# A change to a kernel

A Trainium2 kernel in raw Bass. Each change is traced through the code before it is run; then its result is given, and at the end why.

## The inputs

From the reference program:

~~~python
kernel_name = 'mk_xattn_seq_d4_seqx_r8_398f2a'
~~~

The reference program's inputs, by name, type and shape:

~~~text
x: float32 [16, 128, 256]
ctx_2048: float32 [16, 128, 256]
mask_1x1xSxS2_fc1: float32 [1, 1, 128, 128]
mask_Bx1xSxS2_ff1: float32 [16, 1, 128, 128]
L0_xattn_ln1_s: float32 [256]
L0_xattn_ln1_b: float32 [256]
L0_xattn_w_qkv: float32 [256, 768]
L0_xattn_b_qkv: float32 [768]
L0_xattn_w_ao: float32 [256, 256]
L0_xattn_b_ao: float32 [256]
L0_xattn_ln2_s: float32 [256]
L0_xattn_ln2_b: float32 [256]
L0_xattn_w_q: float32 [256, 256]
L0_xattn_b_q: float32 [256]
L0_xattn_w_kv: float32 [256, 512]
L0_xattn_b_kv: float32 [512]
L0_xattn_w_co: float32 [256, 256]
L0_xattn_b_co: float32 [256]
L0_xattn_ln3_s: float32 [256]
L0_xattn_ln3_b: float32 [256]
L0_xattn_w1: float32 [256, 1024]
L0_xattn_b1: float32 [1024]
L0_xattn_w2: float32 [1024, 256]
L0_xattn_b2: float32 [256]
L1_xattn_ln1_scale: float32 [256]
L1_xattn_ln1_offset: float32 [256]
L1_xattn_wq1: float32 [256, 2048]
L1_xattn_bq1: float32 [2048]
L1_xattn_wk1: float32 [256, 2048]
L1_xattn_bk1: float32 [2048]
L1_xattn_wv1: float32 [256, 2048]
L1_xattn_bv1: float32 [2048]
L1_xattn_wo1: float32 [2048, 256]
L1_xattn_bo1: float32 [256]
L1_xattn_bias_k1: float32 [1, 1, 16, 128]
L1_xattn_bias_v1: float32 [1, 1, 16, 128]
L1_xattn_ln2_scale: float32 [256]
L1_xattn_ln2_offset: float32 [256]
L1_xattn_wq2: float32 [256, 2048]
L1_xattn_bq2: float32 [2048]
L1_xattn_wk2: float32 [256, 2048]
L1_xattn_bk2: float32 [2048]
L1_xattn_wv2: float32 [256, 2048]
L1_xattn_bv2: float32 [2048]
L1_xattn_wo2: float32 [2048, 256]
L1_xattn_bo2: float32 [256]
L1_xattn_bias_k2: float32 [1, 1, 16, 128]
L1_xattn_bias_v2: float32 [1, 1, 16, 128]
L1_xattn_ln_mlp_scale: float32 [256]
L1_xattn_ln_mlp_offset: float32 [256]
L1_xattn_w_fc1: float32 [256, 1024]
L1_xattn_b_fc1: float32 [1024]
L1_xattn_w_fc2: float32 [1024, 256]
L1_xattn_b_fc2: float32 [256]
L2_xattn_w_q: float32 [256, 256]
L2_xattn_w_k: float32 [256, 256]
L2_xattn_w_v: float32 [256, 256]
L2_xattn_w_o: float32 [256, 256]
L2_xattn_alpha: float32 []
L3_xattn_ln1_w: float32 [256]
L3_xattn_ln1_b: float32 [256]
L3_xattn_ln2_w: float32 [256]
L3_xattn_ln2_b: float32 [256]
L3_xattn_maa_x: float32 [256]
L3_xattn_maa_w1: float32 [256, 160]
L3_xattn_maa_w2: float32 [5, 32, 256]
L3_xattn_maa_stack: float32 [1, 5, 256]
L3_xattn_time_decay: float32 [256]
L3_xattn_td_w1: float32 [256, 64]
L3_xattn_td_w2: float32 [64, 256]
L3_xattn_u: float32 [32, 8, 1]
L3_xattn_Wr: float32 [256, 256]
L3_xattn_Wk: float32 [256, 256]
L3_xattn_Wv: float32 [256, 256]
L3_xattn_Wg: float32 [256, 256]
L3_xattn_Wo: float32 [256, 256]
L3_xattn_gn_w: float32 [256]
L3_xattn_gn_b: float32 [256]
L3_xattn_ffn_maa_k: float32 [256]
L3_xattn_ffn_maa_r: float32 [256]
L3_xattn_Wfk: float32 [256, 256]
L3_xattn_Wfr: float32 [256, 256]
L3_xattn_Wfv: float32 [256, 256]
~~~

## The kernel

This version passes the check below. Parts that the changes do not touch are left out, as marked.

~~~python
from contextlib import ExitStack
import numpy as np
import concourse.bass as bass
from concourse import mybir
ALU = mybir.AluOpType
ACT = mybir.ActivationFunctionType
F32 = mybir.dt.float32
F32R = mybir.dt.float32r
AX_X = mybir.AxisListType.X
P = 128
NB = 16
D = 256
KC = D // P
PAIR = 2
NP = NB // PAIR
TOK = NB * P
PT = PAIR * P
EPS = 1e-5
HG = 4
NHG = 4
DMA = 16
# ... lines 22 to 51 left out
WEIGHTS = {
# ... lines 53 to 73 left out
def wait(eng, sem, value):
    if isinstance(value, int) and value <= 0:
        return
    eng.wait_ge(sem, value)
# ... lines 78 to 87 left out
def over_steps(eng, body):
    def step(s):
        for par in range(2):
            body(s * 2 + par, par)
    step(0)
    with eng.Fori(1, NP // 2 - 1) as s:
        step(s)
    step(NP // 2 - 1)
# ... lines 96 to 101 left out
        self.cT = sb("ctx_t", [P, KC, TOK])
# ... lines 103 to 110 left out
        self.mv = sb("mean_var", [P, NB, 2])
        self.rstd = sb("rstd", [P, NB])
# ... lines 113 to 120 left out
        self.banks = ctx.enter_context(nc.psum_tensor("banks", [P, 8, 512], F32))
        self.bank = [self.banks[:, i, :] for i in range(8)]
    def col(self, name, k=0, n=1):
        at = COLUMN_AT[name] + k
        return self.cols[:, at:at + n]
# ... lines 126 to 135 left out
        _, _, at, rows, cols = next(w for w in WEIGHTS[stage] if w[0] == name)
# ... lines 137 to 142 left out
    def load_one(self, sp, stage, wanted=None):
        for name, dram, at, rows, cols in WEIGHTS.get(stage, []):
# ... lines 145 to 171 left out
        self.core, self.free = core, [list(r) for r in FREE[stage]]
# ... lines 173 to 181 left out
        before = [r[0] for r in self.free]
        full = self(name, shape)
        at = next(b for b, r in zip(before, self.free) if r[0] != b)
        before = [r[0] for r in self.free]
# ... lines 186 to 199 left out
        self.core, self.nc, self.prefix, self.all = core, core.nc, prefix, []
# ... lines 201 to 265 left out
def new_rows(core, dve, step, stat, p, update, update_ready, bias=None):
# ... lines 267 to 291 left out
def wide_attention(core, stage, n):
    nc = core.nc
    H, HD = 16, P
    NK = P + 1
    SCALE = float(HD) ** -0.5
# ... lines 297 to 299 left out
    bias_k, bias_v = pre + f"bias_k{n}", pre + f"bias_v{n}"
    with ExitStack() as ctx:
        sb = Space(core, stage)
        sem = Signals(core, ctx, f"w{n}_")
        wo = core.weight(stage, "wo")
# ... lines 305 to 307 left out
        xn = sb("xn", [P, PAIR, D])
        hT, (hT_hi, hT_lo) = sb.split(f"w{n}_hT", [P, KC, PT])
        kv_in, (kv_hi, kv_lo) = sb.split(f"w{n}_kv", [P, KC, PT])
        qT = sb("qT", [P, HG, PT])
        kT = sb("kT", [P, HG, PAIR, NK])
# ... lines 313 to 315 left out
        headT = sb("headT", [P, H, PT])
# ... lines 317 to 326 left out
        bank = core.bank
        LN = bank[7]
# ... lines 329 to 338 left out
        hn_ok, lt_ok, hT_ok = sem("hn_ok"), sem("lt_ok"), sem("hT_ok")
# ... lines 340 to 342 left out
        proj_ok, qk_ok, v_ok = sem("proj_ok"), sem("qk_ok"), sem("v_ok")
# ... lines 344 to 353 left out
            def body(p):
                wait(sp, proj_ok, p * (6 * NHG))
                sp.dma_start(kv_in[:, :, :], core.cT[:, :, bass.ts(p, PT)]).then_inc(kv_in_ok, DMA)
# ... lines 357 to 381 left out
            def body(p):
                if isinstance(p, int) and p == NP - 1:
                    return
                if isinstance(p, int) and p == 0:
                    weight_lo(2)
                    weight_lo(3)
                rows_lo(p + 1)
                context_lo(p + 1)
# ... lines 390 to 394 left out
        def _(pe):
            def ln_transpose(p):
                if not isinstance(p, int) or p > 1:
                    wait(pe, res_ok, (p - 1) * 2 - 1)
                pe.wait_ge(hn_ok, p * PAIR + PAIR)
                for k in range(KC):
                    for b in range(PAIR):
                        mm = pe.transpose(LN[:, k * PT + b * P:k * PT + (b + 1) * P], xn[:, b, k * P:(k + 1) * P], core.ident[:, :])
                mm.then_inc(lt_ok, 1)
# ... lines 404 to 432 left out
            def scores(u, g):
                pe.wait_ge(qk_ok, u * 4 + 4)
                for c, (_, tiles, _) in enumerate(CHUNKS):
                    wait(pe, exp_ok, (u - 1) * NCH + c + 1)
                    for j, (b, i) in enumerate(tiles):
                        mm = pe.matmul(score_tile(c, j), qT[:, i, b * P:(b + 1) * P], kT[:, i, b, :], start=True, stop=True)
                    mm.then_inc(score_ok, 1)
            def prob_transpose(u):
                for b in range(PAIR):
                    pe.wait_ge(prob_ok, u * NCH + 2 + b)
                    wait(pe, head_ok, u * 2 - 1 + b)
                    for i in range(HG):
                        mm = pe.transpose(bank[5 + b][:, i * P:(i + 1) * P], prob[:, b, i, 0:P], core.ident[:, :])
                    mm.then_inc(pt_ok, 1)
# ... lines 447 to 456 left out
            def own_transpose(p):
                pe.wait_ge(own_ok, (p + 1) * NHG)
                if isinstance(p, int) and p == NP - 1:
                    pe.wait_ge(hT_raw, NP)
# ... lines 461 to 474 left out
            def constants():
                pe.wait_ge(head_ok, 2 * (NHG - 1))
                core.wait_loaded(pe, stage, "wo")
# ... lines 478 to 514 left out
        def _(act):
            def layer_norm(p):
                act.wait_ge(lt_ok, p + 1)
                for k in range(KC):
                    done = act.activation(hT[:, k, :], LN[:, k * PT:(k + 1) * PT], ACT.Identity,
                                          scale=core.col(ln_s, k), bias=core.col(ln_b, k))
                done.then_inc(hT_raw, 1)
                act.wait_ge(hT_raw, p + 1)
                act.activation(hT_hi[:, :, :], hT, ACT.Copy).then_inc(hT_hi_ok, 1)
            def context_hi(p):
                act.wait_ge(kv_in_ok, p * DMA + DMA)
                act.activation(kv_hi[:, :, :], kv_in, ACT.Copy).then_inc(kv_hi_ok, 1)
# ... lines 527 to 530 left out
            def copy_v(u, par):
                for b in range(PAIR):
                    act.wait_ge(proj_ok, u * 6 + 5 + b)
                    act.activation(v[:, par, b, :], bank[b][:, :], ACT.Copy).then_inc(v_ok, 1)
            def body(p):
                last = isinstance(p, int) and p == NP - 1
                for g in range(NHG):
# ... lines 538 to 540 left out
                    for c, (_, tiles, _) in enumerate(CHUNKS):
                        act.wait_ge(shift_ok, u * NCH + c + 1)
                        for j, (b, i) in enumerate(tiles):
                            done = act.activation(prob[:, b, i, :], score_tile(c, j), ACT.Exp, scale=SCALE,
                                                  bias=shift[:, b, i:i + 1], accum_out=total[:, b, i:i + 1])
                        done.then_inc(exp_ok, 1)
# ... lines 547 to 565 left out
        def _(dve):
            def normalise(p):
                wait(dve, lt_ok, p)
                for b in range(PAIR):
                    i = p * PAIR + b
                    dve.tensor_scalar(xn[:, b, :], core.x[:, i, :], core.mv[:, i, 0:1], core.rstd[:, bass.ds(i, 1)],
                                      ALU.subtract, ALU.mult).then_inc(hn_ok, 1)
            def copy_qk(g, u, use):
                dve.wait_ge(proj_ok, u * 6 + 1 + use)
                h, bias = (use % 2) * 2, (bq, bk)[use // 2]
                if use < 2:
                    dve.tensor_tensor(qT[:, h:h + 2, :], bank[use % 2][:, :].rearrange("p (h t) -> p h t", h=2),
                                      core.col(bias, g * HG + h, 2)[:, :, None].to_broadcast([P, 2, PT]), ALU.add).then_inc(qk_ok, 1)
                else:
                    dve.tensor_copy(kT[:, h:h + 2, :, P], core.col(bias_k, g * HG + h, 2)[:, :, None].to_broadcast([P, 2, PAIR]))
                    dve.tensor_tensor(kT[:, h:h + 2, :, 0:P], bank[use % 2][:, :].rearrange("p (h b t) -> p h b t", h=2, b=PAIR),
                                      core.col(bias, g * HG + h, 2)[:, :, None, None].to_broadcast([P, 2, PAIR, P]), ALU.add).then_inc(qk_ok, 1)
            def row_max(u):
                wait(dve, own_ok, u)
                for c, (_, tiles, _) in enumerate(CHUNKS):
                    dve.wait_ge(score_ok, u * NCH + c + 1)
                    dve.tensor_reduce(of_chunk(top, c), bank[CHUNKS[c][0]][:, 0:len(tiles) * NK].rearrange("p (j k) -> p j k", k=NK), AX_X,
                                      ALU.max).then_inc(top_step, 1)
                    dve.wait_ge(top_step, u * NCH + c + 1)
                    dve.tensor_scalar(of_chunk(shift, c), of_chunk(top, c), -SCALE, None, ALU.mult).then_inc(shift_ok, 1)
            def scale_probs(u, c):
# ... lines 592 to 595 left out
                dve.tensor_tensor(of_chunk(prob, c), of_chunk(prob, c), of_chunk(inv, c)[:, :, None].to_broadcast([P, n, NK]),
# ... lines 597 to 600 left out
            def copy_heads(g, u):
                for half in range(2):
                    dve.wait_ge(pv_ok, u * 2 + 1 + half)
                    h = g * HG + half * 2
                    dve.tensor_copy(headT[:, h:h + 2, :], bank[5 + half][:, :].rearrange("p (h t) -> p h t", h=2)).then_inc(head_ok, 1)
# ... lines 606 to 608 left out
            def residual(p):
                new_rows(core, dve, res_ok, stat, p, LN[:, :].rearrange("p (b d) -> p b d", b=PAIR), out_ok, obias)
            def body(p):
                first = isinstance(p, int) and p == 0
                last = isinstance(p, int) and p == NP - 1
                for g in range(NHG):
# ... lines 615 to 617 left out
                    if g == 0 and not first:
                        copy_own(p - 1)
                    row_max(u)
# ... lines 621 to 631 left out
                    if g == 0 and not first:
                        residual(p - 1)
                    if g == 1 and not last:
                        normalise(p + 1)
                    if isinstance(u, int) and u == NHG - 1:
                        dve.wait_ge(const_ok, 2)
                        dve.tensor_copy(bvo[:, :], bank[5][0:H, 0:D]).then_inc(const_copied, 1)
                        dve.wait_ge(row_in, DMA)
                        dve.tensor_tensor(obias[:, :], bank[6][:, 0:D], obias[:, :], ALU.add).then_inc(const_copied, 1)
                    copy_heads(g, u)
            rstd_vector(core, dve, root, rstep)
            normalise(0)
# ... lines 644 to 647 left out
            dve.tensor_tensor(own_p[:, 0, :], core.col(bias_v, 0, H), core.col(bv, 0, H), ALU.subtract).then_inc(dv_step, 1)
# ... lines 649 to 654 left out
            copy_own(NP - 1)
            residual(NP - 1)
def narrow_attention(core, stage, kind):
    nc = core.nc
    H, HD = 16, 16
# ... lines 660 to 663 left out
    SCALE = 0.25
# ... lines 665 to 668 left out
    n_mask = 1 if self_attn else NB
    with ExitStack() as ctx:
        sb = Space(core, stage)
        sem = Signals(core, ctx, f"n{kind}_")
        if self_attn:
            wqkv = core.weight(stage, "w_qkv")
            parts = [wqkv[:, :, i * D:(i + 1) * D] for i in range(3)]
        else:
            wkv = core.weight(stage, "w_kv")
            parts = [core.weight(stage, "w_q"), wkv[:, :, 0:D], wkv[:, :, D:2 * D]]
        wo, out_row = core.weight(stage, "w_out"), core.weight(stage, "row")
        mask = sb("mask", [P, n_mask, P])
        less = sb("less", [P, n_mask, P])
        xn = sb("xn", [P, PAIR, D])
        hT = sb("hT", [P, 2, KC, PT])
        kv_in = hT if self_attn else sb("kv_in", [P, 2, KC, PT])
        qT = sb("qT", [P, 2, KC, PT])
        kT = sb("kT", [P, 2, KC, 2, PT])
        v = sb("v", [P, 2, PAIR, H // 2, 3, HD])
        ones = sb("ones", [P, 3, HD])
        prob = sb("prob", [P, 4, H, P])
        probT = sb("probT", [P, 2, TH, P])
        shift = sb("shift", [P, 4, H])
        over = sb("over", [P, KC, P])
        headT = sb("headT", [P, 2, KC, PT])
        x_row = sb("x_row", [P, PAIR, D])
# ... lines 695 to 700 stand in the diff
            bias_q, bias_k, bias_v = [(pre + "b_qkv", i * KC) for i in range(3)]
        else:
            bias_q, bias_k, bias_v = (pre + "b_q", 0), (pre + "b_kv", 0), (pre + "b_kv", KC)
        mask_in = sem("mask_in")
        root, rstep, less_ok, made = sem("root"), sem("rstep"), sem("less_ok"), sem("made")
        const_ok, row_ok = sem("const_ok"), sem("row_ok")
        normed, lnT_ok, hT_ok = sem("normed"), sem("lnT_ok"), sem("hT_ok")
        kv_loaded = [sem(f"kv_loaded{par}") for par in range(2)]
        q_done, k_done, v_done = sem("q_done"), sem("k_done"), sem("v_done")
        q_ok, k_ok, v_ok = sem("q_ok"), sem("k_ok"), sem("v_ok")
        scored, masked, lessed, top_ok, exp_ok = (sem(s) for s in ("scored", "masked", "lessed", "top_ok", "exp_ok"))
# ... lines 712 to 740 stand in the diff
            gp.memset(ones[:, :, :], 1.0).then_inc(made, 1)
            gp.wait_ge(made, 2)
            gp.memset(ones[:, 1, :], 0.0).then_inc(made, 1)
            gp.memset(half[:, :], 1.0).then_inc(made, 1)
            gp.wait_ge(made, 4)
            gp.tensor_tensor(half[:, 0:1], core.head_rows[:, 0:1], core.head_rows[:, 2:3], ALU.add).then_inc(made, 1)
            gp.wait_ge(made, 5)
            gp.tensor_tensor(half[:, 0:1], half[:, 0:1], core.head_rows[:, 4:5], ALU.add).then_inc(made, 1)
            gp.wait_ge(made, 6)
            gp.tensor_tensor(half[:, 0:1], half[:, 0:1], core.head_rows[:, 6:7], ALU.add).then_inc(made, 1)
            gp.wait_ge(made, 7)
            gp.tensor_tensor(half[:, 1:2], half[:, 1:2], half[:, 0:1], ALU.subtract).then_inc(made, 1)
# ... lines 753 to 787 stand in the diff
                mm.then_inc(lnT_ok, 1)
            def project_tile(to, part, tile, moving):
# ... lines 790 to 838 stand in the diff
                    if b == 0:
                        pe.wait_ge(v_ok, p + 1)
                for den in range(2):
                    at = den * KC * P + c * P
                    for e in range(2):
                        for j in range(NT):
                            of = ones[:, e:e + 2, :] if den else v[:, par, b, c * NT + j, e:e + 2, :]
# ... lines 846 to 861 stand in the diff
                for k in range(KC):
# ... lines 863 to 929 stand in the diff
                    h = g * 4 + i
# ... lines 931 to 973 stand in the diff
            def normalise(p):
# ... lines 975 to 1007 stand in the diff
                wait(dve, out_ok, p - 1)
                dve.tensor_tensor(headT[:, par, :, b * P:(b + 1) * P], CTX[:, 0:KC * P].rearrange("p (k t) -> p k t", k=KC),
                                  over[:, :, :], ALU.mult).then_inc(head_ok, 1)
# ... lines 1011 to 1059 stand in the diff
    with ExitStack() as ctx:
        sb = Space(core, stage)
        sem = Signals(core, ctx, f"m{stage}_")
        w1, w2, out_row = (core.weight(stage, w) for w in ("w1", "w2", "row"))
        (w1_hi, w1_lo), (w2_hi, w2_lo) = (
            (core.place_r(f"m{stage}_{w}_hi", hi_at, shape), core.place_r(f"m{stage}_{w}_lo", core.weight_at(stage, w), shape))
            for w, hi_at, shape in (("w1", LATE, [P, KC, 4 * D]), ("w2", LATE + KC * 4 * D, [P, NF, D])))
        xn = sb("xn", [P, PAIR, D])
        hT, (hT_hi, hT_lo) = sb.split(f"m{stage}_hT", [P, KC, PT])
        gT, (gT_hi, gT_lo) = sb.split(f"m{stage}_gT", [P, 2, NF, PT])
        w1_halves = [slice(h * (2 * D), (h + 1) * (2 * D)) for h in range(2)]
        bank = core.bank
        root, rstep = sem("root"), sem("rstep")
        hn_ok, lt_ok, hT_ok = sem("hn_ok"), sem("lt_ok"), sem("hT_ok")
        up_ok, gelu_ok, out_ok, res_ok, stat = sem("up_ok"), sem("gelu_ok"), sem("out_ok"), sem("res_ok"), sem("stat")
        w_hi_ok, w1_ok, w2_ok = sem("w_hi_ok"), sem("w1_ok"), sem("w2_ok")
        hT_raw, hT_hi_ok, g_hi_ok, g_ok = sem("hT_raw"), sem("hT_hi_ok"), sem("g_hi_ok"), sem("g_ok")
        block = ctx.enter_context(nc.Block())
        def within(p, ahead):
            return not isinstance(p, int) or p + ahead < NP
# ... lines 1080 to 1083 left out
        def _(gp):
            def rows_lo(p):
                gp.wait_ge(hT_hi_ok, p + 1)
                gp.tensor_tensor(hT_lo[:, :, :], hT, hT_hi[:, :, :], ALU.subtract).then_inc(hT_ok, 1)
            def hidden_lo(p, par):
                for c in range(NF // 2):
                    two = slice(2 * c, 2 * c + 2)
                    gp.wait_ge(g_hi_ok, p * (NF // 2) + c + 1)
                    gp.tensor_tensor(gT_lo[:, par, two, :], gT[:, par, two, :], gT_hi[:, par, two, :], ALU.subtract).then_inc(g_ok, 1)
            def body(p, par):
                if within(p, 2):
                    rows_lo(p + 2)
                if within(p, 1):
                    hidden_lo(p + 1, 1 - par)
# ... lines 1098 to 1102 left out
            over_steps(gp, body)
        @block.tensor
        def _(pe):
            def ln_transpose(p):
                pe.wait_ge(hn_ok, p * PAIR + PAIR)
                wait(pe, hT_raw, p)
                for k in range(KC):
                    for b in range(PAIR):
                        mm = pe.transpose(bank[6][:, k * PT + b * P:k * PT + (b + 1) * P], xn[:, b, k * P:(k + 1) * P], core.ident[:, :])
                mm.then_inc(lt_ok, 1)
            def up(p):
                pe.wait_ge(hT_ok, p + 1)
                for f in range(NF):
                    if isinstance(p, int) and p == 0 and f % (NF // 2) == 0:
# ... lines 1117 to 1133 left out
            def body(p, par):
                if within(p, 1):
                    up(p + 1)
                if within(p, 2):
                    ln_transpose(p + 2)
                if isinstance(p, int) and p == 0:
                    pe.wait_ge(w2_ok, 1)
                down(p, par)
            ln_transpose(0)
            up(0)
            ln_transpose(1)
            over_steps(pe, body)
        @block.scalar
        def _(act):
            def layer_norm(p):
                act.wait_ge(lt_ok, p + 1)
                for k in range(KC):
                    done = act.activation(hT[:, k, :], bank[6][:, k * PT:(k + 1) * PT], ACT.Identity,
                                          scale=core.col(ln_s, k), bias=core.col(ln_b, k))
                done.then_inc(hT_raw, 1)
                act.wait_ge(hT_raw, p + 1)
                act.activation(hT_hi[:, :, :], hT, ACT.Copy).then_inc(hT_hi_ok, 1)
            def activate(p, par):
                for f in range(NF):
                    if f % 2 == 0:
                        act.wait_ge(up_ok, p * (NF // 2) + f // 2 + 1)
                    act.activation(gT[:, par, f, :], bank[f // 2][:, (f % 2) * PT:(f % 2 + 1) * PT], gelu,
                                   bias=core.col(b1, f)).then_inc(gelu_ok, 1)
            def hidden_hi(p, par):
                for c in range(NF // 2):
                    two = slice(2 * c, 2 * c + 2)
                    act.wait_ge(gelu_ok, p * NF + 2 * c + 2)
                    act.activation(gT_hi[:, par, two, :], gT[:, par, two, :], ACT.Copy).then_inc(g_hi_ok, 1)
            def body(p, par):
                if within(p, 1):
                    activate(p + 1, 1 - par)
                if within(p, 2):
                    layer_norm(p + 2)
                if within(p, 1):
                    hidden_hi(p + 1, 1 - par)
# ... lines 1174 to 1186 left out
        def _(dve):
            def normalise(p):
                wait(dve, lt_ok, p)
                for b in range(PAIR):
                    i = p * PAIR + b
                    dve.tensor_scalar(xn[:, b, :], core.x[:, i, :], core.mv[:, i, 0:1], core.rstd[:, bass.ds(i, 1)],
                                      ALU.subtract, ALU.mult).then_inc(hn_ok, 1)
            def body(p, par):
                if within(p, 2):
                    normalise(p + 2)
                new_rows(core, dve, res_ok, stat, p, bank[4 + par][:, :].rearrange("p (b d) -> p b d", b=PAIR), out_ok, out_row)
# ... lines 1198 to 1205 left out
def single_attention(core, stage):
    nc = core.nc
    SCALE = float(D) ** -0.5
    pre = "L2_xattn_"
    with ExitStack() as ctx:
        sb = Space(core, stage)
        sem = Signals(core, ctx, f"s_")
        wo, alpha = core.weight(stage, "w_o"), core.weight(stage, "alpha")
# ... lines 1214 to 1217 left out
        kv_in, kv_r = sb.split("s_kv", [P, KC, PT])
        qT, kT = (sb(t, [P, KC, PT]) for t in ("qT", "kT"))
        v = sb("v", [P, PAIR, D])
        prob, probT = sb("prob", [P, PAIR, P]), sb("probT", [P, PAIR, P])
        headT = sb("headT", [P, KC, PT])
        scaled = sb("scaled", [P, PAIR, D])
        top, shift, total, inv = (sb(t, [P, PAIR]) for t in ("top", "shift", "total", "inv"))
        bank = core.bank
        xi_ok, xt_ok, xT_ok, kv_ok = sem("xi_ok"), sem("xt_ok"), sem("xT_ok"), sem("kv_ok")
        q_ready, k_ready, v_ready = sem("q_ready"), sem("k_ready"), sem("v_ready")
        q_ok, k_ok, v_ok = sem("q_ok"), sem("k_ok"), sem("v_ok")
# ... lines 1229 to 1234 left out
        def within(p, ahead):
            return not isinstance(p, int) or p + ahead < NP
        halves = lambda t, n: t[:, :].rearrange("p (k t) -> p k t", k=n)
        @block.sync
        def _(sp):
            def body(p):
                wait(sp, v_ready, p)
                sp.dma_start(kv_in[:, :, :], core.cT[:, :, bass.ts(p, PT)]).then_inc(kv_in_ok, DMA)
# ... lines 1243 to 1245 left out
        def _(gp):
# ... lines 1247 to 1249 left out
            def context_lo(p):
                gp.wait_ge(kv_hi_ok, p + 1)
                gp.tensor_tensor(kv_r[1][:, :, :], kv_in, kv_r[0][:, :, :], ALU.subtract).then_inc(kv_ok, 1)
            def body(p, par):
                if within(p, 1):
                    context_lo(p + 1)
                if within(p, 2):
                    rows_lo(p + 2)
# ... lines 1258 to 1262 left out
        def _(pe):
# ... lines 1264 to 1276 left out
            def project_qk(p):
                pe.wait_ge(xT_ok, p + 1)
                wait(pe, q_ok, p)
                project(p, bank[1], wq, xT_r, q_ready)
                wait(pe, k_ok, p)
                pe.wait_ge(kv_ok, p + 1)
                project(p, bank[2], wk, kv_r, k_ready)
            def project_v(p):
                pe.wait_ge(kv_ok, p + 1)
                wait(pe, v_ok, p)
# ... lines 1287 to 1291 left out
            def scores(p):
                pe.wait_ge(q_ok, p + 1)
                pe.wait_ge(k_ok, p + 1)
# ... lines 1295 to 1300 left out
            def prob_transpose(p):
                pe.wait_ge(prob_ok, p + 1)
                for b in range(PAIR):
                    mm = pe.transpose(bank[5][:, b * P:(b + 1) * P], prob[:, b, :], core.ident[:, :])
                mm.then_inc(pt_ok, 1)
# ... lines 1306 to 1313 left out
            def project_out(p):
                pe.wait_ge(headT_ok, p + 1)
                wait(pe, scaled_ok, p)
                for b in range(PAIR):
                    for k in range(KC):
                        mm = pe.matmul(bank[7][:, b * D:(b + 1) * D], headT[:, k, b * P:(b + 1) * P], wo[:, k, :], start=(k == 0), stop=(k == KC - 1))
                mm.then_inc(out_ok, 1)
# ... lines 1321 to 1348 left out
            def copy_v(p):
                act.wait_ge(v_ready, p + 1)
                wait(act, pv_ok, p)
                act.activation(v[:, :, :], halves(bank[3], PAIR), ACT.Copy).then_inc(v_ok, 1)
# ... lines 1353 to 1380 left out
            def copy_q(p):
                dve.wait_ge(q_ready, p + 1)
                dve.tensor_copy(qT[:, :, :], halves(bank[1], KC)).then_inc(q_ok, 1)
            def copy_k(p):
                dve.wait_ge(k_ready, p + 1)
                dve.tensor_copy(kT[:, :, :], halves(bank[2], KC)).then_inc(k_ok, 1)
# ... lines 1387 to 1423 left out
def recurrence(core, stage):
# ... lines 1425 to 1433 left out
    with ExitStack() as ctx:
# ... lines 1435 to 1442 left out
        xn = sb("xn", [P, PAIR, D])
# ... lines 1444 to 1449 left out
        kT, vT, rT = (sb(n, [P, 2, KC, PT]) for n in ("kT", "vT", "rT"))
# ... lines 1451 to 1470 left out
        bank = core.bank
        VB = core.banks[:, 0:2, :].rearrange("p n c -> p (n c)").rearrange("p (j t) -> p j t", j=J)
        OG = bank[2]
        MIX = [bank[i] for i in (4, 5, 3, 4, 5)]
        gn_in = sem("gn_in")
        root, rstep, made = sem("root"), sem("rstep"), sem("made")
# ... lines 1477 to 1481 left out
        vb_ready, kv_ok, decay_ok, scan_ok, q_ok, prod_ok, sum_ready = (sem(n) for n in ("vb", "kv_ok", "decay_ok", "scan_ok", "q_ok", "prod_ok", "sum"))
# ... lines 1483 to 1502 left out
            def slot(p, par):
                if exists(p - 1):
                    sp.wait_ge(result_ok, p)
                    sp.dma_start(core.out[bass.ds((p - 1) * PAIR, PAIR), :, :].rearrange("b t d -> t b d"), result[:, :, :]).then_inc(stored, DMA)
# ... lines 1507 to 1542 left out
            def slot(p, par):
                if exists(p):
                    for s in range(UNITS):
                        if s == UNITS - 1 and exists(p + 1):
                            add_xa(p + 1)
                        times_r(p, par, s)
                    scale_and_gate(p, par)
# ... lines 1550 to 1810 left out
            def copy_k(a, par):
                dve.wait_ge(ready["k"], a + 1)
                dve.tensor_copy(kT[:, par, :, :], halves(bank[5])).then_inc(read["k"], 1)
            def copy_v(a, par):
                dve.wait_ge(ready["v"], a + 1)
                dve.tensor_copy(vT[:, par, :, :], halves(bank[3])).then_inc(read["v"], 1)
# ... lines 1817 to 1952 left out
        core = Core(nc, ctx, dram, out)
# ... lines 1954 to 2006 left out
~~~

## The check

Each version is built for the chip and then run in the instruction-level simulator with its race detector on. The run must end, and the outputs must be finite and agree with the reference within bounds. A version can fail by a data race, a semaphore race, a deadlock, NaN or inf, wrong values, a read of memory that it has not written, or a refusal by the build. The simulator fills memory that was never written with NaN and refuses most reads of bytes that still belong to an earlier tile.

## Change 1, to the kernel above

~~~diff
--- before.py
+++ after.py
@@ -695,6 +695,8 @@
         half = sb("half", [P, 2])
         q_bias = sb("q_bias", [P, KC])
         bank = core.bank
+        parity = lambda p: p % 2
+        in_pair = lambda n: (n // PAIR, parity(n // PAIR), n % PAIR)
         SC = core.banks[:, 0:NT, :]
         TR, QV, MISC, CTX = bank[4], bank[5], bank[6], bank[7]
         if self_attn:
@@ -712,29 +714,26 @@
         trans_ok, probT_ok, pv_ok = sem("trans_ok"), sem("probT_ok"), sem("pv_ok")
         over_ok, head_ok, out_ok, x_row_ok, added, stat = (sem(s) for s in ("over_ok", "head_ok", "out_ok", "x_row_ok", "added", "stat"))
         block = ctx.enter_context(nc.Block())
-        def within(p, ahead):
-            return not isinstance(p, int) or p + ahead < NP
-        def first(p):
-            return isinstance(p, int) and p == 0
+        def slots(slot):
+            for n in range(NB):
+                slot(n, n // PAIR, n % PAIR == 0)
         @block.sync
         def _(sp):
-            def load_context(p, par):
+            def load_context(p):
                 wait(sp, v_done, p - 1)
-                sp.dma_start(kv_in[:, par, :, :], core.cT[:, :, bass.ts(p, PT)]).then_inc(kv_loaded[par], DMA)
+                sp.dma_start(kv_in[:, parity(p), :, :], core.cT[:, :, p * PT:(p + 1) * PT]).then_inc(kv_loaded[parity(p)], DMA)
             if self_attn:
                 sp.dma_start(mask[:, 0, :], core.dram["mask_self"]).then_inc(mask_in, DMA)
             else:
-                load_context(0, 0)
-                load_context(1, 1)
+                load_context(0)
+                load_context(1)
                 sp.dma_start(mask[:, :, :], core.dram["mask_cross"].rearrange("b q k -> q b k")).then_inc(mask_in, DMA)
             core.load(sp, stage)
             if self_attn:
                 sp.wait_ge(core.ctx_in, DMA)
             else:
-                def body(p, par):
-                    if within(p, 2):
-                        load_context(p + 2, par)
-                over_steps(sp, body)
+                for p in range(2, NP):
+                    load_context(p)
         @block.gpsimd
         def _(gp):
             gp.memset(v[:, :, :, :, :, :], 0.0).then_inc(made, 1)
@@ -753,35 +752,33 @@
             gp.wait_ge(mask_in, DMA)
             gp.tensor_scalar(less[:, :, :], mask[:, :, :], MASKED, -MASKED, ALU.mult, ALU.add).then_inc(less_ok, 1)
             gp.wait_ge(less_ok, 1)
-            def add_less(p, par, b):
-                n = p * PAIR + b
-                m = less[:, 0:1, :] if self_attn else less[:, bass.ds(n, 1), :]
+            def add_less(n):
+                _, par, b = in_pair(n)
+                m = less[:, 0:1, :] if self_attn else less[:, n:n + 1, :]
                 for c in range(KC):
                     gp.wait_ge(masked, n * KC + (c + 1))
                     to = prob[:, par * 2 + b, c * TH:(c + 1) * TH, :]
                     gp.tensor_tensor(to, to, m.to_broadcast([P, TH, P]), ALU.add).then_inc(lessed, 1)
             def add_row(p):
                 wait(gp, added, p)
-                gp.tensor_tensor(x_row[:, :, :], core.x[:, bass.ds(p * PAIR, PAIR), :], out_row[:, None, :].to_broadcast([P, PAIR, D]),
+                gp.tensor_tensor(x_row[:, :, :], core.x[:, p * PAIR:(p + 1) * PAIR, :], out_row[:, None, :].to_broadcast([P, PAIR, D]),
                                  ALU.add).then_inc(x_row_ok, 1)
-            def body(p, par):
-                if within(p, 1):
-                    add_less(p + 1, 1 - par, 0)
-                if not first(p):
-                    add_row(p - 1)
-                if within(p, 1):
-                    add_less(p + 1, 1 - par, 1)
-            add_less(0, 0, 0)
-            add_less(0, 0, 1)
+            def slot(n, r, even):
+                if n + 2 < NB:
+                    add_less(n + 2)
+                if even and r > 0:
+                    add_row(r - 1)
+            add_less(0)
+            add_less(1)
             gp.wait_ge(row_ok, 1)
-            for p in range(NP):
-                body(p, p % 2)
+            slots(slot)
             add_row(NP - 1)
         @block.tensor
         def _(pe):
             def ln_transpose(p):
                 pe.wait_ge(normed, p * PAIR + PAIR)
                 wait(pe, k_ok, p)
+                wait(pe, added, p - 3)
                 for k in range(KC):
                     for b in range(PAIR):
                         mm = pe.transpose(MISC[:, k * PT + b * P:k * PT + (b + 1) * P], xn[:, b, k * P:(k + 1) * P], core.ident[:, :])
@@ -790,49 +787,51 @@
                 for k in range(KC):
                     mm = pe.matmul(to, parts[part][:, k, tile * P:(tile + 1) * P], moving(k), start=(k == 0), stop=(k == KC - 1))
                 return mm
-            def project_q(p, par):
+            def project_q(p, t):
+                if t == 0:
+                    pe.wait_ge(hT_ok, p + 1)
+                    wait(pe, v_ok, p)
+                mm = project_tile(QV[:, t * PT:(t + 1) * PT], 0, t, lambda k: hT[:, parity(p), k, :])
+                if t == KC - 1:
+                    mm.then_inc(q_done, 1)
+            def project_k(p):
                 pe.wait_ge(hT_ok, p + 1)
-                wait(pe, v_ok, p)
-                for t in range(KC):
-                    mm = project_tile(QV[:, t * PT:(t + 1) * PT], 0, t, lambda k: hT[:, par, k, :])
-                mm.then_inc(q_done, 1)
-            def project_k(p, par):
-                pe.wait_ge(hT_ok, p + 1)
-                wait(pe, added, p - 2)
-                k_in = (lambda k: hT[:, par, k, :]) if self_attn else (lambda k: core.cT[:, k, bass.ts(p, PT)])
+                k_in = (lambda k: hT[:, parity(p), k, :]) if self_attn else (lambda k: core.cT[:, k, p * PT:(p + 1) * PT])
                 for t in range(KC):
                     mm = project_tile(MISC[:, t * PT:(t + 1) * PT], 1, t, k_in)
                 mm.then_inc(k_done, 1)
-            def project_v(p, par):
-                pe.wait_ge(q_ok, p + 1)
-                if not self_attn:
-                    pe.wait_ge(kv_loaded[par], (p - par) * (DMA // 2) + DMA)
-                for b in range(PAIR):
-                    for k in range(KC):
-                        mm = pe.matmul(QV[:, b * D:(b + 1) * D], kv_in[:, par, k, b * P:(b + 1) * P], parts[2][:, k, :],
-                                       start=(k == 0), stop=(k == KC - 1))
-                mm.then_inc(v_done, 1)
-            def scores(p, par, b):
-                n = p * PAIR + b
+            def project_v(p, b):
+                if b == 0:
+                    pe.wait_ge(q_ok, p + 1)
+                    if not self_attn:
+                        pe.wait_ge(kv_loaded[parity(p)], (p // 2 + 1) * DMA)
+                for k in range(KC):
+                    mm = pe.matmul(QV[:, b * D:(b + 1) * D], kv_in[:, parity(p), k, b * P:(b + 1) * P], parts[2][:, k, :],
+                                   start=(k == 0), stop=(k == KC - 1))
+                if b == PAIR - 1:
+                    mm.then_inc(v_done, 1)
+            def scores(n):
+                p, par, b = in_pair(n)
                 if b == 0:
                     pe.wait_ge(q_ok, p + 1)
                     pe.wait_ge(k_ok, p + 1)
-                wait(pe, masked, n * KC)
                 for c in range(KC):
+                    wait(pe, masked, (n - 1) * KC + (c + 1))
                     for r in range(NT):
                         rows = slice(r * ROWS_OF, (r + 1) * ROWS_OF)
                         mm = pe.matmul(SC[:, r, c * 2 * P:(c + 1) * 2 * P], qT[rows, par, c, b * P:(b + 1) * P],
                                        kT[rows, par, c, :, b * P:(b + 1) * P], start=True, stop=True)
-                mm.then_inc(scored, 1)
-            def prob_transpose(p, par, b, g):
-                u = (p * PAIR + b) * 4 + g
+                    mm.then_inc(scored, 1)
+            def prob_transpose(n, g):
+                _, par, b = in_pair(n)
+                u = n * 4 + g
                 pe.wait_ge(exp_ok, u + 1)
                 wait(pe, probT_ok, u)
                 for i in range(4):
                     mm = pe.transpose(TR[:, i * P:(i + 1) * P], prob[:, par * 2 + b, g * 4 + i, :], core.ident[:, :])
                 mm.then_inc(trans_ok, 1)
-            def weigh_values(p, par, b, c):
-                n = p * PAIR + b
+            def weigh_values(n, c):
+                p, par, b = in_pair(n)
                 pe.wait_ge(probT_ok, n * 4 + 2 * c + 2)
                 if c == 0:
                     wait(pe, head_ok, n)
@@ -846,16 +845,13 @@
                             mm = pe.matmul(CTX[j * ROWS_OF:(j + 1) * ROWS_OF, at:at + P], of.rearrange("p a d -> p (a d)"),
                                            probT[:, c, 2 * j + e, :], start=(e == 0), stop=(e == 1))
                 mm.then_inc(pv_ok, 1)
-            def project_out(p, par):
+            def project_out(p):
                 pe.wait_ge(head_ok, p * PAIR + PAIR)
-                if within(p, 3):
-                    pe.wait_ge(hT_ok, p + 4)
-                else:
-                    pe.wait_ge(k_ok, NP)
-                    pe.wait_ge(added, p)
+                pe.wait_ge(k_ok, min(p + 4, NP))
+                wait(pe, added, p)
                 for b in range(PAIR):
                     for k in range(KC):
-                        mm = pe.matmul(MISC[:, b * D:(b + 1) * D], headT[:, par, k, b * P:(b + 1) * P], wo[:, k, :], start=(k == 0), stop=(k == KC - 1))
+                        mm = pe.matmul(MISC[:, b * D:(b + 1) * D], headT[:, parity(p), k, b * P:(b + 1) * P], wo[:, k, :], start=(k == 0), stop=(k == KC - 1))
                 mm.then_inc(out_ok, 1)
             def constant():
                 core.wait_loaded(pe, stage, "w_out")
@@ -863,67 +859,74 @@
                     mm = pe.matmul(CTX[:, 0:D], core.col(bias_v[0], bias_v[1] + k).to_broadcast([P, P]), wo[:, k, :],
                                    start=(k == 0), stop=(k == KC - 1))
                 mm.then_inc(const_ok, 1)
-            def body(p, par):
-                for b in range(PAIR):
-                    prob_transpose(p, par, b, 0)
-                    if b == 1:
-                        weigh_values(p, par, 0, 1)
-                    elif not first(p):
-                        weigh_values(p - 1, 1 - par, 1, 1)
-                    if within(p, 1):
-                        scores(p + 1, 1 - par, b)
-                    prob_transpose(p, par, b, 1)
-                    if within(p, 2):
-                        if b == 0:
-                            ln_transpose(p + 2)
-                        else:
-                            project_q(p + 2, par)
-                    weigh_values(p, par, b, 0)
-                    prob_transpose(p, par, b, 2)
-                    if b == 0 and within(p, 1):
-                        project_v(p + 1, 1 - par)
-                    if b == 1 and within(p, 2):
-                        project_k(p + 2, par)
-                    prob_transpose(p, par, b, 3)
-                    if b == 0 and not first(p):
-                        project_out(p - 1, 1 - par)
+            def slot(n, r, even):
+                if even and r + 2 < NP:
+                    project_k(r + 2)
+                if not even and r > 0:
+                    project_out(r - 1)
+                prob_transpose(n, 0)
+                if n > 0:
+                    weigh_values(n - 1, 1)
+                prob_transpose(n, 1)
+                if even and r + 2 < NP:
+                    project_q(r + 2, 0)
+                if not even and r + 3 < NP:
+                    ln_transpose(r + 3)
+                prob_transpose(n, 2)
+                weigh_values(n, 0)
+                if even and r + 2 < NP:
+                    project_q(r + 2, 1)
+                if not even and r + 2 < NP:
+                    project_v(r + 2, 0)
+                prob_transpose(n, 3)
+                if not even and r + 2 < NP:
+                    project_v(r + 2, 1)
+                if n + 3 < NB:
+                    scores(n + 3)
+            constant()
             core.wait_loaded(pe, stage, *(["w_qkv"] if self_attn else ["w_q", "w_kv"]))
             ln_transpose(0)
+            project_k(0)
             project_q(0, 0)
-            project_k(0, 0)
+            project_q(0, 1)
             ln_transpose(1)
+            scores(0)
             project_v(0, 0)
-            scores(0, 0, 0)
+            project_v(0, 1)
+            project_k(1)
+            scores(1)
+            project_q(1, 0)
             project_q(1, 1)
-            project_k(1, 1)
-            scores(0, 0, 1)
-            constant()
+            ln_transpose(2)
+            scores(2)
+            project_v(1, 0)
+            project_v(1, 1)
             pe.wait_ge(row_ok, 1)
-            over_steps(pe, body)
-            weigh_values(NP - 1, 1, 1, 1)
-            project_out(NP - 1, 1)
+            slots(slot)
+            weigh_values(NB - 1, 1)
+            project_out(NP - 1)
         @block.scalar
         def _(act):
-            def layer_norm(p, par):
+            def layer_norm(p):
                 act.wait_ge(lnT_ok, p + 1)
                 wait(act, v_done, p - 1)
                 for k in range(KC):
-                    done = act.activation(hT[:, par, k, :], MISC[:, k * PT:(k + 1) * PT], ACT.Identity,
+                    done = act.activation(hT[:, parity(p), k, :], MISC[:, k * PT:(k + 1) * PT], ACT.Identity,
                                           scale=core.col(ln_s, k), bias=core.col(ln_b, k))
                 done.then_inc(hT_ok, 1)
-            def copy_q(p, par):
+            def copy_q(p):
                 act.wait_ge(q_done, p + 1)
-                wait(act, scored, p * PAIR - 2)
+                wait(act, scored, (p * PAIR - 2) * KC)
                 for t in range(KC):
-                    done = act.activation(qT[:, par, t, :], QV[:, t * PT:(t + 1) * PT], ACT.Identity, scale=SCALE, bias=q_bias[:, t:t + 1])
+                    done = act.activation(qT[:, parity(p), t, :], QV[:, t * PT:(t + 1) * PT], ACT.Identity, scale=SCALE, bias=q_bias[:, t:t + 1])
                 done.then_inc(q_ok, 1)
-            def copy_v(p, par):
+            def copy_v(p):
                 act.wait_ge(v_done, p + 1)
                 wait(act, pv_ok, p * 4 - 4)
-                act.activation(v[:, par, :, :, 0:3:2, :].rearrange("p b h e d -> p (b h) e d"),
+                act.activation(v[:, parity(p), :, :, 0:3:2, :].rearrange("p b h e d -> p (b h) e d"),
                                QV[:, :].rearrange("p (n e d) -> p n e d", e=2, d=HD), ACT.Copy).then_inc(v_ok, 1)
-            def exps(p, par, b, g):
-                n = p * PAIR + b
+            def exps(n, g):
+                _, par, b = in_pair(n)
                 if g % 2 == 0:
                     act.wait_ge(top_ok, n * KC + (g // 2 + 1))
                 for i in range(4):
@@ -931,43 +934,39 @@
                     done = act.activation(prob[:, par * 2 + b, h, :], prob[:, par * 2 + b, h, :], ACT.Exp,
                                           bias=shift[:, par * 2 + b, h:h + 1])
                 done.then_inc(exp_ok, 1)
-            def copy_probs(p, b, g):
-                n = p * PAIR + b
+            def copy_probs(n, g):
                 act.wait_ge(trans_ok, n * 4 + (g + 1))
                 wait(act, pv_ok, n * KC + (g // 2 - 1))
                 act.activation(probT[:, g // 2, (g % 2) * 4:(g % 2) * 4 + 4, :], TR[:, :].rearrange("p (h q) -> p h q", h=4),
                                ACT.Copy).then_inc(probT_ok, 1)
-            def body(p, par):
-                for b in range(PAIR):
-                    exps(p, par, b, 0)
-                    if b == 1:
-                        copy_probs(p, 0, 3)
-                    elif not first(p):
-                        copy_probs(p - 1, 1, 3)
-                    exps(p, par, b, 1)
-                    copy_probs(p, b, 0)
-                    exps(p, par, b, 2)
-                    copy_probs(p, b, 1)
-                    if within(p, 2):
-                        if b == 0:
-                            layer_norm(p + 2, par)
-                        else:
-                            copy_q(p + 2, par)
-                    exps(p, par, b, 3)
-                    copy_probs(p, b, 2)
-                    if b == 0 and within(p, 1):
-                        copy_v(p + 1, 1 - par)
+            def slot(n, r, even):
+                exps(n, 0)
+                if n > 0:
+                    copy_probs(n - 1, 3)
+                exps(n, 1)
+                copy_probs(n, 0)
+                if even and r + 1 < NP:
+                    copy_v(r + 1)
+                exps(n, 2)
+                copy_probs(n, 1)
+                if not even and r + 3 < NP:
+                    layer_norm(r + 3)
+                exps(n, 3)
+                copy_probs(n, 2)
+                if even and r + 2 < NP:
+                    copy_q(r + 2)
             rstd_scalar(core, act, root)
             act.activation(q_bias[:, :], core.col(*bias_q, KC), ACT.Copy, scale=SCALE).then_inc(root, 1)
             act.wait_ge(root, 2)
             act.wait_ge(made, 1)
-            layer_norm(0, 0)
-            copy_q(0, 0)
-            layer_norm(1, 1)
-            copy_v(0, 0)
-            copy_q(1, 1)
-            over_steps(act, body)
-            copy_probs(NP - 1, 1, 3)
+            layer_norm(0)
+            copy_q(0)
+            layer_norm(1)
+            copy_v(0)
+            copy_q(1)
+            layer_norm(2)
+            slots(slot)
+            copy_probs(NB - 1, 3)
             load_sqrt_table(core, act)
         @block.vector
         def _(dve):
@@ -975,33 +974,33 @@
                 wait(dve, lnT_ok, p)
                 for b in range(PAIR):
                     i = p * PAIR + b
-                    dve.tensor_scalar(xn[:, b, :], core.x[:, i, :], core.mv[:, i, 0:1], core.rstd[:, bass.ds(i, 1)],
+                    dve.tensor_scalar(xn[:, b, :], core.x[:, i, :], core.mv[:, i, 0:1], core.rstd[:, i:i + 1],
                                       ALU.subtract, ALU.mult).then_inc(normed, 1)
-            def copy_k(p, par):
+            def copy_k(p):
                 dve.wait_ge(k_done, p + 1)
-                wait(dve, scored, p * PAIR - 2)
+                wait(dve, scored, (p * PAIR - 2) * KC)
                 for t in range(KC):
                     for e in range(2):
-                        done = dve.tensor_scalar(kT[:, par, t, e, :], MISC[:, t * PT:(t + 1) * PT], core.col(bias_k[0], bias_k[1] + t),
+                        done = dve.tensor_scalar(kT[:, parity(p), t, e, :], MISC[:, t * PT:(t + 1) * PT], core.col(bias_k[0], bias_k[1] + t),
                                                  half[:, e:e + 1], ALU.add, ALU.mult)
                 done.then_inc(k_ok, 1)
-            def mask_scores(p, par, b):
-                n = p * PAIR + b
-                dve.wait_ge(scored, n + 1)
+            def mask_scores(n):
+                _, par, b = in_pair(n)
                 wait(dve, trans_ok, n * 4 - 12)
-                m = mask[:, 0:1, :] if self_attn else mask[:, bass.ds(n, 1), :]
+                m = mask[:, 0:1, :] if self_attn else mask[:, n:n + 1, :]
                 for c in range(KC):
+                    dve.wait_ge(scored, n * KC + (c + 1))
                     dve.tensor_tensor(prob[:, par * 2 + b, c * TH:(c + 1) * TH, :].rearrange("p (r e) k -> p r e k", e=2),
                                       SC[:, :, c * 2 * P:(c + 1) * 2 * P].rearrange("p r (e k) -> p r e k", e=2),
                                       m[:, :, None, :].to_broadcast([P, NT, 2, P]), ALU.mult).then_inc(masked, 1)
-            def row_max(p, par, b):
-                n = p * PAIR + b
+            def row_max(n):
+                _, par, b = in_pair(n)
                 for c in range(KC):
                     dve.wait_ge(lessed, n * KC + (c + 1))
                     heads = slice(c * TH, (c + 1) * TH)
                     dve.tensor_reduce(shift[:, par * 2 + b, heads], prob[:, par * 2 + b, heads, :], AX_X, ALU.max, negate=True).then_inc(top_ok, 1)
-            def divide(p, par, b):
-                n = p * PAIR + b
+            def divide(n):
+                p, par, b = in_pair(n)
                 dve.wait_ge(pv_ok, n * KC + 2)
                 dve.reciprocal(over[:, :, :], CTX[:, KC * P:2 * KC * P].rearrange("p (k t) -> p k t", k=KC)).then_inc(over_ok, 1)
                 dve.wait_ge(over_ok, n + 1)
@@ -1011,49 +1010,50 @@
             def residual(p):
                 dve.wait_ge(out_ok, p + 1)
                 dve.wait_ge(x_row_ok, p + 1)
-                rows = slice(p * PAIR, p * PAIR + PAIR)
-                dve.tensor_tensor(core.x[:, rows, :], x_row[:, :, :], MISC[:, :].rearrange("p (b d) -> p b d", b=PAIR), ALU.add).then_inc(added, 1)
+                dve.tensor_tensor(core.x[:, p * PAIR:(p + 1) * PAIR, :], x_row[:, :, :], MISC[:, :].rearrange("p (b d) -> p b d", b=PAIR),
+                                  ALU.add).then_inc(added, 1)
+            def statistics(p):
                 dve.wait_ge(added, p + 1)
                 for b in range(PAIR):
                     dve.bn_stats(core.stats[:, b, :], core.x[:, p * PAIR + b, :]).then_inc(stat, 1)
                 dve.wait_ge(stat, p * PAIR + PAIR)
                 for b in range(PAIR):
                     dve.bn_aggr(core.mv[:, p * PAIR + b, :], core.stats[:, b, :])
-            def body(p, par):
-                for b in range(PAIR):
-                    if b == 0:
-                        row_max(p, par, 1)
-                    elif within(p, 1):
-                        row_max(p + 1, 1 - par, 0)
-                    if b == 1:
-                        divide(p, par, 0)
-                    elif not first(p):
-                        divide(p - 1, 1 - par, 1)
-                    if within(p, 1):
-                        mask_scores(p + 1, 1 - par, b)
-                    if b == 0 and within(p, 2):
-                        normalise(p + 2)
-                    if b == 1 and not first(p):
-                        residual(p - 1)
-                    if b == 1 and within(p, 2):
-                        copy_k(p + 2, par)
+            def slot(n, r, even):
+                if n + 2 < NB:
+                    mask_scores(n + 2)
+                if even and r + 2 < NP:
+                    copy_k(r + 2)
+                if not even and r > 0:
+                    residual(r - 1)
+                if n > 0:
+                    divide(n - 1)
+                if n + 1 < NB:
+                    row_max(n + 1)
+                if not even and r > 0:
+                    statistics(r - 1)
+                if n == 0:
+                    normalise(3)
+                if not even and r + 4 < NP:
+                    normalise(r + 4)
             rstd_vector(core, dve, root, rstep)
             normalise(0)
-            normalise(1)
-            dve.wait_ge(made, 8)
-            copy_k(0, 0)
-            dve.wait_ge(mask_in, DMA)
-            mask_scores(0, 0, 0)
-            copy_k(1, 1)
-            mask_scores(0, 0, 1)
             core.wait_loaded(dve, stage, "row")
             dve.wait_ge(const_ok, 1)
             dve.tensor_tensor(out_row[:, :], CTX[:, 0:D], out_row[:, :], ALU.add).then_inc(row_ok, 1)
-            row_max(0, 0, 0)
-            for p in range(NP):
-                body(p, p % 2)
-            divide(NP - 1, 1, 1)
+            dve.wait_ge(made, 8)
+            copy_k(0)
+            normalise(1)
+            dve.wait_ge(mask_in, DMA)
+            mask_scores(0)
+            copy_k(1)
+            normalise(2)
+            mask_scores(1)
+            row_max(0)
+            slots(slot)
+            divide(NB - 1)
             residual(NP - 1)
+            statistics(NP - 1)
 def mlp(core, stage, ln_s, ln_b, b1, gelu):
     nc = core.nc
     NF = 4 * D // P
~~~

### Trace

1. Hunks, all in `narrow_attention`:
- Helpers `parity`, `in_pair`; `slots` replaces `within`, `first`, `over_steps`, so all loops are static.
- SP: `load_context(p)`, `kv_loaded[parity]`.
- GpSimd: `add_less(n)`, `add_row` in slot order.
- `ln_transpose` gains `wait(pe, added, p - 3)`; `project_k` loses `wait(pe, added, p - 2)`.
- `project_q`, `project_v` split per tile (QV, bank 5); the `kv_loaded` value is written another way.
- `scores`: `scored` raised and `masked` awaited per c (SC, banks 0 to NT-1).
- `project_out` (MISC, bank 6) waits `k_ok >= min(p+4, NP)`, `added >= p`.
- PE, ACT, DVE: new slot orders and prologues; `constant()` first; `scored` waits scaled by KC; `statistics` split from `residual`.

2. MISC order on PE. Prologue: ln0, pk0, ln1, pk1, ln2. Slot 0: pk2. Slot 1: ln3. Slot 2: pk3. Slot 3: po0, ln4. Slot 4: pk4. Slot 5: po1, ln5. Does each writer wait for the previous reader?
- pk(p) waits `hT_ok >= p+1`, raised by `layer_norm(p)`, the reader of ln(p).
- ln(p) waits `k_ok >= p` (`copy_k(p-1)`) and `added >= p-3`: ln4 needs added 1, from `residual(0)`, the reader of po0.
- po(r-1) follows pk(r+2) and waits `k_ok >= r+3`, from `copy_k(r+2)`. For r=5, po4 needs 8, from `copy_k(7)`.
- po5, po6 and po7 wait `added >= p`, the residual of the one before.
Every overwrite of bank 6 is behind its reader.

3. QV order: pq(p,0), pq(p,1), pv(p,0), pv(p,1). pq waits `v_ok >= p`, which is `copy_v(p-1)`; pv waits `q_ok >= p+1`, which is `copy_q(p)`. `q_done` and `v_done` sit on the last tile; the Trainium skill, "TensorE: Matmul & The Clock Gate", states that matmuls start and end in program order, so that increment covers the first tile. `kv_loaded`: p=2 gives 32 on parity 0, the second load there; p=7 gives 64, the fourth on parity 1. `load_context(p)` waits `v_done >= p-1`, pv(p-2), the last reader of that half.

4. SC. The old wait, `masked >= n*KC` before any matmul, let PE write only after both chunks of n-1 were read, and the old DVE wait was for the whole of `scores(n)`. The new lines are:
- PE: `wait(pe, masked, (n - 1) * KC + (c + 1))`, then `SC[:, r, c * 2 * P:(c + 1) * 2 * P]` for every r, then `mm.then_inc(scored, 1)` inside the c loop.
- DVE: `dve.wait_ge(scored, n * KC + (c + 1))`, then a read of `SC[:, :, c * 2 * P:(c + 1) * 2 * P]`.
`SC = core.banks[:, 0:NT, :]` and a bank holds 512 columns. Chunk 0 is columns 0:256 and chunk 1 is columns 256:512 of the same banks, on 128 partitions (the stationary operand has P columns).

5. Byte for byte the order holds: write (n,c) waits for read (n-1,c), and read (n,c) waits for write (n,c). By bank it does not.
- n=0: the PE waits are -1 and 0, both skipped by `wait`. PE writes c=0, `scored`=1, and goes on to c=1. DVE in `mask_scores(0)` needs only `scored >= 1` to read chunk 0. None of its earlier waits (`k_done`, `lnT_ok >= 1`, `mask_in` and `const_ok` among them) comes from `scores(0)`. Nothing orders that read against the c=1 matmuls into the same banks.
- n=1: write c=0 waits `masked >= 1`, raised after the read of (0, c=0). The read of (0, c=1) may be running. `project_k(1)` lies between, with `hT_ok >= 2`; the chain `layer_norm(1)`, ln1, `normalise(1)` precedes `mask_scores(0)` on DVE, so it adds no order.
- n=2: ln2 waits `normed >= 6`, from `normalise(2)`, which DVE issues before `mask_scores(1)`. Write (2, c=0) waits `masked >= 3` and is unordered with read (1, c=1).
- n=15: write c=0 waits 29, read (14, c=1) raises 30; the same gap.
The Trainium skill, "PSUM — Partial Sum Buffer", states that a TensorE write and a VectorE read on one bank and quadrant collide even on disjoint columns, and that the guard belongs on the bank, not the address. This is an unordered PSUM bank conflict, present from the prologue on.

6. `qT`, `kT`: `copy_q(p)` and `copy_k(p)` overwrite the half of p-2 and wait `scored >= (2p-2)*2`. For p=2 that is 4, reached after `scores(1)`; p=7 needs 24, after `scores(11)`, the last reader for pair 5. The scaling matches the doubled count. `hT`: `layer_norm(p)` waits `v_done >= p-1`, and pv(p-2) follows pq(p-2) and pk(p-2) on PE.

7. `prob` slot `par*2+b` equals n mod 4. `mask_scores(n)` waits `trans_ok >= 4n-12`, all transposes of n-4. `shift` is rewritten by `row_max(n)` behind `lessed`, `masked`, that same wait, and so behind `exps(n-4)`. `v`: `copy_v(p)` waits `pv_ok >= 4p-4`, all weighing of pair p-2; `copy_v(r+1)` in even slots covers 1 to 7.

8. CTX and `out_row`: `constant()` writes bank 7 first; DVE reads it after `const_ok` and raises `row_ok`; PE waits `row_ok` before `slots`, where the first `weigh_values` stands. `constant` waits for `w_out`; the bodies of `core.load` and `wait_loaded` are left out.

9. `core.x`, `core.mv`: `normalise(r+4)` reads rows that `residual` has not yet changed, since `residual(r-1)` touches pair r-1. Calls: 0, 1, 2, then 3 in slot 0, 4 to 7 in slots 1, 3, 5, 7. `normalise(p)` waits `lnT_ok >= p` before rewriting `xn`. `x_row`: `add_row(p)` waits `added >= p`, `residual(p)` waits `x_row_ok >= p+1`. `statistics(p)` keeps the `added` and `stat` waits of the old block.

10. Is there a cycle of waits? Prologue: `scores(1)` needs `mask_scores(0)`, whose DVE predecessors need only pk0 and ln0. `copy_k(1)` needs pk1; `normalise(2)` needs ln1; `scores(2)` needs `q_ok >= 2`, `k_ok >= 2`, `mask_scores(1)`, all reachable. Slot 0: pk2 needs `layer_norm(2)`, after `copy_q(1)` on ACT. pq(2,0) needs `copy_v(1)`, placed after `copy_probs(0,0)`, and pv1 is done. `scores(3)` needs `mask_scores(2)`, first in DVE slot 0. Slot 1: ln3 needs `normalise(3)` and `copy_k(2)` from DVE slot 0; pv(2,0) needs `copy_q(2)`, last in ACT slot 0; `normalise(4)` needs ln3. Slot 3: po0 needs `head_ok >= 2` (`divide(1)`, DVE slot 2, after `weigh_values(1,1)` in PE slot 2) and `copy_k(3)`. DVE slot 3 opens with `mask_scores(5)`, needing `scores(5)` at the end of PE slot 2, then `residual(0)`, which needs po0 and `add_row(0)` from GpSimd slot 2; that follows `add_less(4)`, fed by DVE slot 2. ln4 then proceeds. Tail: `divide(15)` follows `weigh_values(15,1)`, po7 follows it, `add_row(7)` needs `residual(6)` from slot 15. These waits all point backwards.

11. Counts, byte-level guards and wait chains close. The one fault is step 5: PE matmuls into one half of the SC banks with no order against the DVE read of the other half, first at `scores(0)` chunk 1 against `mask_scores(0)` chunk 0. The missing order is in the code on every schedule; a detector that judged by bytes alone would leave a pass. The forecast is a data race by PSUM bank conflict.

Verdict before the run: it fails with a data race (chance of passing: 14 in 100).

### Result

The version failed with a data race.

~~~text
PsumBankConflict: PSUM bank conflict (core 0): DVE READ(banks) and the earlier PE WRITE(banks) both use PSUM bank 0, partitions 0-31, and nothing orders them: the earlier instruction is PE instruction #23 and engine DVE is only synchronized with PE instructions through #22.
Prior Instruction I-292 :  PE Matmult out=[dt.float32@banks_set+256:[[4096, 128], [1, 256]]] in=[dt.float32@arena_set+15616:[[42496, 32], [256, 2], [1, 128]], dt.float32@arena_set+14336:[[42496, 32], [1, 128]]] start_tensor_calc=True stop_tensor_calc=True tile_size=(32, 128) tile_position=(0, 0) 
Current Instruction I-2216 : DVE TensorTensor wait:S[nself_scored]>=1 out=[dt.float32@arena_set+18736:[[42496, 128], [1, 1024]]] in=[dt.float32@banks_set:[[4096, 128], [512, 4], [1, 256]], dt.float32@arena_set+12288:[[42496, 128], [0, 4], [0, 2], [1, 128]]] op=AluOpType.mult  update:S[nself_masked]++1
~~~

## Trying a fix

Step 5 found it. The message's DVE read of `banks`, behind `nself_scored` >= 1, is chunk 0 of `mask_scores(0)`; PE instruction #23 writes `banks_set+256`, chunk 1 of `scores(0)`, in the same bank 0. Both handoffs need whole-bank counts.

~~~diff
--- before.py
+++ after.py
@@ -817,5 +817,5 @@
                     pe.wait_ge(k_ok, p + 1)
                 for c in range(KC):
-                    wait(pe, masked, (n - 1) * KC + (c + 1))
+                    wait(pe, masked, n * KC)
                     for r in range(NT):
                         rows = slice(r * ROWS_OF, (r + 1) * ROWS_OF)
@@ -990,5 +990,5 @@
                 m = mask[:, 0:1, :] if self_attn else mask[:, n:n + 1, :]
                 for c in range(KC):
-                    dve.wait_ge(scored, n * KC + (c + 1))
+                    dve.wait_ge(scored, (n + 1) * KC)
                     dve.tensor_tensor(prob[:, par * 2 + b, c * TH:(c + 1) * TH, :].rearrange("p (r e) k -> p r e k", e=2),
                                       SC[:, :, c * 2 * P:(c + 1) * 2 * P].rearrange("p r (e k) -> p r e k", e=2),
~~~

Each read of the score banks now follows both chunks of `scores(n)`, and each write of `scores(n)` follows both reads of n-1. `scored` still rises KC times per n, so `copy_q` and `copy_k` keep valid counts. Neither wait closes a cycle, since `mask_scores(n)` needs only `scores(n)` and that only `mask_scores(n-1)`. The remaining risk is a second fault in the new slot order that the early stop hid; banks 4 to 7 and the other counts recount cleanly. Chance of passing: 84 in 100.

The patched version passed the check.

The pass confirms the cause and rules out a deadlock from the two stricter waits; the version was not run on a chip. The word "only" in the argument about a cycle was too strong: `mask_scores(n)` also waits for `trans_ok`, and `scores(n)` with an even n also waits for `q_ok` and `k_ok`. The patch leaves those waits as they were. The patch cures the fault: whole-bank order now holds in both directions. It gives up the overlap of PE and DVE between the chunks of one n, so the `scored` increment per chunk gains nothing. The three-slot lead of `scores(n + 3)` and the rest of the change stay.

## Why change 1 failed

The rule that decides is in the Trainium skill, "PSUM — Partial Sum Buffer": the guard goes by bank and quadrant, so disjoint columns do not help. Before the change, `mm.then_inc(scored, 1)` stood after the c loop, `dve.wait_ge(scored, n + 1)` came before both reads, and `wait(pe, masked, n * KC)` came before both chunks.

By that page a chip would be harmed when the two accesses overlap in time, with a collision error and wrong read data (not run).

The trace in hindsight. Step 5 decided it; its n=0 case is the reported pair.

Step 5, n=15, "the same gap", overlooks a wait: `scores(15)` follows `weigh_values(12, 0)`, which needs `head_ok >= 12` from `divide(11)`, queued on DVE behind `mask_scores(14)`. The gap between read (15, c=0) and write (15, c=1) does remain.

Step 10, "need only pk0 and ln0", is false: DVE also waits on `const_ok` from `constant()`, and on `made`, `mask_in` and the `row` load. No cycle follows, and the patched version ran to its end with these waits in place.

Step 4 lacked NT; the message shows 4 banks. Step 8 rested on left-out load code. The doubt of step 11 is settled: the detector judges by bank.

To carry over. When a semaphore between PE and a PSUM reader is made finer, one increment per chunk, check whether the chunks are separate banks or column ranges of the same banks and quadrants; in the second case every write must be ordered against every read of the same bank and quadrant, whatever the columns. One way is for the reader to wait for all chunks and the next writer for all reads, as in the patch; another is for the writer of each chunk to wait until the read of the chunk before it has ended.
